# A change to a kernel

A Trainium2 kernel in Tile for eight cores. Each change is traced through the code before it is run; then its result is given, and at the end why.

## The reference

~~~python
import numpy as np
import jax
import jax.numpy as jnp
def _softmax(x, axis=-1):
    return jax.nn.softmax(x, axis=axis)
def _gelu(x):
    return jax.nn.gelu(x, approximate=True)
def _silu(x):
    return jax.nn.silu(x)
def _sigmoid(x):
    return jax.nn.sigmoid(x)
def _layernorm(x, axis=-1, eps=1e-05):
    m = jnp.mean(x, axis=axis, keepdims=True)
    v = jnp.var(x, axis=axis, keepdims=True)
    return (x - m) / jnp.sqrt(v + eps)
def _scatter_add(tgt, idx, src, axis=0):
    return tgt.at[idx].add(src)
def _segment_sum(src, seg, n):
    return jax.ops.segment_sum(src, seg, n)
kernel_name = 'mk_adj_ffn_d1_adj_r2_e0c368'
def setup_float32(seed: int=0):
    np.random.seed(seed)
    _w = jnp.asarray
    def _rec_inputs():
        import jax
        import jax.numpy as jnp
        _gk = jax.random.key(0)
        x = -0.0003929 + 0.9999 * jax.random.normal(jax.random.fold_in(_gk, 1), (128, 64, 128), jnp.float32)
        _w = (1.0 + jnp.arange(64, dtype=jnp.float32)) ** (-0.5)
        _w = _w / _w.mean()
        _pij = jnp.clip(0.0625 * _w[:, None] * _w[None, :], 0.0, 1.0)
        _a = jax.random.uniform(jax.random.fold_in(_gk, 2), (64, 64)) < _pij
        _a = jnp.logical_or(_a, jnp.swapaxes(_a, -1, -2))
        _a = jnp.logical_or(_a, jnp.eye(64, dtype=bool))
        _af = _a.astype(jnp.float32)
        _af = _af * jax.random.uniform(jax.random.fold_in(_gk, 3), (64, 64), jnp.float32, 0.05, 1)
        adj = _af
        return (x, adj)
    x, adj = _rec_inputs()
    def _L0_gnn_setup():
        import jax, jax.numpy as jnp
        import numpy as np
        EPS = 1e-05
        def _batchnorm(x, gamma, beta):
            mu = jnp.mean(x, axis=0)
            var = jnp.var(x, axis=0)
            return (x - mu) * jax.lax.rsqrt(var + EPS) * gamma + beta
        key = jax.random.key(0)
        ks = jax.random.split(key, 4)
        b, n, d, h, o = (32, 1024, 128, 256, 128)
        features = jax.random.normal(ks[0], (b, n, d), dtype=jnp.float32)
        A = jax.random.uniform(ks[1], (n, n), dtype=jnp.float32)
        lim1 = float(np.sqrt(6.0 / (d + h)))
        W1 = jax.random.uniform(ks[2], (h, d), minval=-lim1, maxval=lim1, dtype=jnp.float32)
        b1 = jnp.zeros((h,), jnp.float32)
        lim2 = float(np.sqrt(6.0 / (h + o)))
        W2 = jax.random.uniform(ks[3], (o, h), minval=-lim2, maxval=lim2, dtype=jnp.float32)
        b2 = jnp.zeros((o,), jnp.float32)
        g1 = jnp.ones((h,), jnp.float32)
        be1 = jnp.zeros((h,), jnp.float32)
        g2 = jnp.ones((o,), jnp.float32)
        be2 = jnp.zeros((o,), jnp.float32)
        return {'features': features, 'A': A, 'W1': W1, 'b1': b1, 'g1': g1, 'be1': be1, 'W2': W2, 'b2': b2, 'g2': g2, 'be2': be2}
    _L0_gnn_all = _L0_gnn_setup()
    _L0_gnn_in = {k: v for k, v in _L0_gnn_all.items() if k in ('W1', 'b1', 'g1', 'be1', 'W2', 'b2', 'g2', 'be2')}
    del _L0_gnn_all
    def _L0_ffn_setup():
        import jax, jax.numpy as jnp
        import numpy as np
        N_EXPERTS = 8
        TOP_K = 2
        key = jax.random.key(0)
        ks = jax.random.split(key, 5)
        B, T, C, E, H = (8, 1024, 128, 8, 341)
        scale = 1.0 / np.sqrt(C)
        return {'x': jax.random.normal(ks[0], (B, T, C), dtype=jnp.float32), 'router_w': jax.random.normal(ks[1], (E, C), dtype=jnp.float32) * scale, 'w1': jax.random.normal(ks[2], (E, H, C), dtype=jnp.float32) * scale, 'w2': jax.random.normal(ks[3], (E, C, H), dtype=jnp.float32) * (1.0 / np.sqrt(H)), 'w3': jax.random.normal(ks[4], (E, H, C), dtype=jnp.float32) * scale}
    _L0_ffn_all = _L0_ffn_setup()
    _L0_ffn_in = {k: v for k, v in _L0_ffn_all.items() if k in ('router_w', 'w1', 'w2', 'w3')}
    del _L0_ffn_all
    return {'x': x, 'adj': adj, 'L0_gnn_W1': _L0_gnn_in['W1'], 'L0_gnn_b1': _L0_gnn_in['b1'], 'L0_gnn_g1': _L0_gnn_in['g1'], 'L0_gnn_be1': _L0_gnn_in['be1'], 'L0_gnn_W2': _L0_gnn_in['W2'], 'L0_gnn_b2': _L0_gnn_in['b2'], 'L0_gnn_g2': _L0_gnn_in['g2'], 'L0_gnn_be2': _L0_gnn_in['be2'], 'L0_ffn_router_w': _L0_ffn_in['router_w'], 'L0_ffn_w1': _L0_ffn_in['w1'], 'L0_ffn_w2': _L0_ffn_in['w2'], 'L0_ffn_w3': _L0_ffn_in['w3']}
def reference_float32(x, adj, L0_gnn_W1, L0_gnn_b1, L0_gnn_g1, L0_gnn_be1, L0_gnn_W2, L0_gnn_b2, L0_gnn_g2, L0_gnn_be2, L0_ffn_router_w, L0_ffn_w1, L0_ffn_w2, L0_ffn_w3):
    import jax
    import jax.numpy as jnp
    def _L0_gnn_ref(features, A, W1, b1, g1, be1, W2, b2, g2, be2):
        import jax, jax.numpy as jnp
        import numpy as np
        EPS = 1e-05
        def _batchnorm(x, gamma, beta):
            mu = jnp.mean(x, axis=0)
            var = jnp.var(x, axis=0)
            return (x - mu) * jax.lax.rsqrt(var + EPS) * gamma + beta
        b, n, d = features.shape
        A_norm = A + jnp.eye(n, dtype=A.dtype)
        deg = jnp.sum(A_norm, axis=0) + jnp.sum(A_norm, axis=1) - jnp.diagonal(A_norm)
        dinv = jax.lax.rsqrt(deg)
        A_hat = A_norm * dinv[:, None] * dinv[None, :]
        agg = jnp.einsum('nm,bmd->bnd', A_hat, features)
        x = agg.reshape(-1, d)
        h = jax.nn.relu(_batchnorm(x @ W1.T + b1, g1, be1))
        out = h @ W2.T + b2
        out = _batchnorm(out, g2, be2)
        return out.reshape(b, n, -1)
    def _L0_ffn_ref(x, router_w, w1, w2, w3):
        import jax, jax.numpy as jnp
        import numpy as np
        N_EXPERTS = 8
        TOP_K = 2
        B, T, C = x.shape
        flat = x.reshape(-1, C)
        logits = flat @ router_w.T
        probs = jax.nn.softmax(logits, axis=-1)
        topk_probs, topk_idx = jax.lax.top_k(probs, TOP_K)
        topk_probs = topk_probs / (jnp.sum(topk_probs, axis=-1, keepdims=True) + 1e-09)
        onehot = jax.nn.one_hot(topk_idx, N_EXPERTS, dtype=flat.dtype)
        gates = jnp.einsum('nk,nke->ne', topk_probs, onehot)
        h1 = jnp.einsum('nc,ehc->neh', flat, w1)
        h3 = jnp.einsum('nc,ehc->neh', flat, w3)
        h = jax.nn.silu(h1) * h3
        y = jnp.einsum('neh,ech->nec', h, w2)
        out = jnp.einsum('ne,nec->nc', gates, y)
        return out.reshape(B, T, C)
    x = x + _L0_gnn_ref(_layernorm(x, axis=-1), adj, L0_gnn_W1, L0_gnn_b1, L0_gnn_g1, L0_gnn_be1, L0_gnn_W2, L0_gnn_b2, L0_gnn_g2, L0_gnn_be2)
    x = x + _L0_ffn_ref(_layernorm(x, axis=-1), L0_ffn_router_w, L0_ffn_w1, L0_ffn_w2, L0_ffn_w3)
    return x
_drawn_inputs = setup_float32
def setup_float32(seed=0):
    import zlib
    import numpy as np
    out = dict(_drawn_inputs(seed))
    spreads = {'L0_gnn_b1': (0.0, 0.1),
     'L0_gnn_g1': (1.0, 0.2),
     'L0_gnn_be1': (0.0, 0.1),
     'L0_gnn_b2': (0.0, 0.1),
     'L0_gnn_g2': (1.0, 0.2),
     'L0_gnn_be2': (0.0, 0.1)}
    factors = {}
    for name, (base, spread) in spreads.items():
        noise = np.random.default_rng([zlib.crc32(name.encode()), seed]).standard_normal(out[name].shape)
        drawn = base * np.exp(spread * noise) if base else spread * noise
        out[name] = jnp.asarray(drawn.astype(out[name].dtype))
    for name, factor in factors.items():
        out[name] = (out[name] * factor).astype(out[name].dtype)
    return out
def setup_inputs():
    return {k: jnp.asarray(v).astype(jnp.bfloat16) for k, v in setup_float32(0).items()}
def reference(**inputs):
    out = reference_float32(**{k: v.astype(jnp.float32) for k, v in inputs.items()})
    return jax.tree.map(lambda v: v.astype(jnp.bfloat16), out)
~~~

## The kernel

This version passes the check below.

~~~python
import concourse.bass as bass
import concourse.tile as tile
from concourse import mybir
from concourse.libnrt import PhysicalAddress, fabric_of
from concourse.replica_groups import get_dma_mask_from_physical, logical_to_physical_core_id
BF = mybir.dt.bfloat16
F32 = mybir.dt.float32
AF = mybir.ActivationFunctionType
ALU = mybir.AluOpType
AX = mybir.AxisListType
ET = mybir.EngineType
EPS = 1e-5
TOK = 1024
NT = 8
E, H, C = 8, 341, 128
T, Q = 11, 31
NG = 2
KP = 124
NCH = NG * T
HU = 114
CAP = 64
def input_shard_spec():
    return {"x": (("core_a", "core_b", "hbm"), None, None)}
def kernel(tc, ins, outs):
    nc = tc.nc
    with (
        tc.sbuf_pool(name="const", bufs=1) as cp,
        tc.sbuf_pool(name="act", bufs=4) as wp,
        tc.psum_pool(name="ps", bufs=1) as pp,
        tc.manual_schedule(engines={ET.PE, ET.Activation, ET.DVE, ET.Pool, ET.SP}),
    ):
        body(tc, nc, ins, outs[0], cp, wp, pp)
def body(tc, nc, ins, out, cp, wp, pp):
    V, S, G, PE = nc.vector, nc.scalar, nc.gpsimd, nc.tensor
    group = [list(range(8))]
    def sb(shape, dt, name, pool=cp, **kw):
        return pool.tile(shape, dt, name=name, **kw)
    def psum(name, tag, dt):
        return pp.tile([128, 512 if dt is F32 else 1024], dt, name=name, tag=tag, bufs={"g": 6, "w": 1, "d": 1}[tag])
    def psg(name, dt=F32):
        return psum(name, "g", dt)
    def psw(name, dt=F32):
        return psum(name, "w", dt)
    def psd(name, dt=F32):
        return psum(name, "d", dt)
    x_tok = sb([128, NT, C], BF, "x_tok")
    adj = sb([128, 64], BF, "adj")
    xr = ins["x"].rearrange("b n c -> (b n) c").rearrange("(t p) c -> p t c", p=128)
    w1n = sb([128, 2, 128], BF, "w1n")
    w2n = sb([128, 256], BF, "w2n")
    rwn = sb([8, 128], BF, "rwn")
    bn = sb([128, 6], BF, "bn")
    nat = {nm: sb([KP, NG, T * C], BF, nm + "nat") for nm in ("w1", "w3")}
    nat["w2"] = sb([C, E, H], BF, "w2nat")
    for t in (0, 2):
        nc.sync.dma_start(out=x_tok[:, t:t + 2, :], in_=xr[:, t:t + 2, :])
    nc.sync.dma_start(out=w1n[:], in_=ins["L0_gnn_W1"].rearrange("(j p) c -> p j c", p=128))
    for t in (4, 6):
        nc.sync.dma_start(out=x_tok[:, t:t + 2, :], in_=xr[:, t:t + 2, :])
    nc.sync.dma_start(out=w2n[:], in_=ins["L0_gnn_W2"][:, :])
    nc.sync.dma_start(out=rwn[:], in_=ins["L0_ffn_router_w"][:, :])
    for nm in ("w1", "w3"):
        nc.sync.dma_start(
            out=nat[nm][:],
            in_=ins["L0_ffn_" + nm].rearrange("e h c -> (e h c)").rearrange("(g p f) -> p g f", g=NG, p=KP))
    rank = nc.sync.partition_id()
    epsc = sb([128, 1], F32, "epsc")
    V.memset(epsc[:], EPS)
    warm = sb([128, 1], F32, "warm")
    S.activation(warm[:], epsc[:], AF.Sqrt)
    ones_f = sb([128, 128], F32, "ones_f")
    id_f = sb([128, 128], F32, "id_f")
    id2 = sb([64, 2, 64], F32, "id2")
    a64 = sb([64, 2, 64], F32, "a64")
    mhalf = sb([128, 4], F32, "mhalf")
    V.memset(mhalf[:], -0.5)
    G.memset(ones_f[:], 1.0)
    G.affine_select(out=id_f[:], in_=ones_f[:], compare_op=ALU.is_equal, fill=0.0, base=0,
                    pattern=[[-1, 128]], channel_multiplier=1)
    G.dma_start(out=adj[:], in_=ins["adj"][:, :].unsqueeze(0).to_broadcast([2, 64, 64]))
    G.dma_start(out=bn[:, 0:2], in_=ins["L0_gnn_g1"].rearrange("(j p) -> p j", p=128))
    G.dma_start(out=bn[:, 2:4], in_=ins["L0_gnn_be1"].rearrange("(j p) -> p j", p=128))
    jmat = sb([128, 1], BF, "jmat")
    V.memset(jmat[:], 1.0 / C)
    ident = sb([128, 128], BF, "ident")
    V.tensor_copy(ident[:], id_f[:])
    offd = sb([128, 64], BF, "offd")
    for pb in (slice(0, 64), slice(64, 128)):
        V.tensor_scalar(offd[pb, :], id_f[pb, pb], -1.0, 1.0, ALU.mult, ALU.add)
    cmat = sb([128, 128], BF, "cmat")
    V.tensor_scalar(cmat[:], id_f[:], -1.0 / C, None, ALU.add)
    def keep_warm(ps, n):
        for _ in range(n):
            PE.matmul(ps[:, 0:128], lhsT=ident[:], rhs=ident[:], start=True, stop=True)
    idle0 = psw("idle0")
    keep_warm(idle0, 13)
    twice = lambda m: m.unsqueeze(1).to_broadcast([64, 2, 64])
    flat = lambda m: m.rearrange("p a b -> p (a b)")
    V.tensor_copy(id2[:], twice(id_f[0:64, 0:64]))
    dg = psg("dg")
    st = sb([128, NT, 6], F32, "st")
    mv = sb([128, NT, 2], F32, "mv")
    rstd = sb([128, NT], F32, "rstd")
    xTn = sb([128, 2, 512], BF, "xTn")
    w1T = sb([128, 256], BF, "w1T_gnn")
    w1c = sb([128, 256], BF, "w1c")
    w2T = sb([128, 264], BF, "w2T_gnn")
    gs = sb([128, NT, 256], BF, "gs")
    junk = sb([128, 64], F32, "junk")
    rsum = sb([128, 1], F32, "rsum")
    dinv = sb([128, 1], F32, "dinv")
    ahs = sb([64, 3, 64], F32, "ahs")
    V.memset(ahs[:], 0.0)
    ahT = sb([128, 128], BF, "ahT")
    def ln_stats(t):
        V.bn_stats(st[:, t, :], x_tok[:, t, :])
    def ln_aggr(t):
        V.bn_aggr(mv[:, t, :], st[:, t, :])
    def ln_sqrt(hf):
        sl = slice(4 * hf, 4 * hf + 4)
        S.activation(rstd[:, sl], mv[:, sl, 1], AF.Sqrt, bias=epsc[:, 0:1], scale=1.0)
    def ln_rec(hf):
        sl = slice(4 * hf, 4 * hf + 4)
        V.reciprocal(rstd[:, sl], rstd[:, sl])
    xT_ps = [psd("xT_ps0", BF), psg("xT_ps1", BF)]
    def x_trans(ts):
        for t in ts:
            PE.transpose(xT_ps[t // 4][:, t % 4 * 128:(t % 4 + 1) * 128], x_tok[:, t, :], ident[:])
    g_ps = {}
    def lin1(t):
        if t % 2 == 0:
            g_ps[t] = psg(f"g{t}")
        g = g_ps[t // 2 * 2][:, (t % 2) * 256:(t % 2) * 256 + 256]
        g_ps[t, 0] = g
        PE.matmul(g, lhsT=xTn[:, t // 4, (t % 4) * 128:(t % 4 + 1) * 128], rhs=w1c[:], start=True, stop=True)
    def lin1_out(t, eng):
        if eng is S:
            S.activation(gs[:, t, :], g_ps[t, 0], AF.Identity, scale=rstd[:, t:t + 1])
        else:
            eng.tensor_scalar(gs[:, t, :], g_ps[t, 0], rstd[:, t:t + 1], None, ALU.mult)
    x_trans(range(4))
    keep_warm(idle0, 1)
    wt_ps = psg("wt_ps", BF)
    for j in range(2):
        PE.transpose(wt_ps[:, j * 128:(j + 1) * 128], w1n[:, j, :], ident[:])
    keep_warm(idle0, 2)
    x_trans(range(4, 6))
    S.copy(xTn[:, 0, :], xT_ps[0][:, 0:512])
    for t in range(4):
        ln_stats(t)
    G.tensor_tensor(a64[:], twice(adj[0:64, :]), id2[:], ALU.add)
    upto = sb([128, 128], BF, "upto")
    iot = sb([128, CAP, 8], BF, "iot")
    G.affine_select(out=upto[:], in_=ones_f[:], compare_op=ALU.is_ge, fill=0.0, base=0,
                    pattern=[[1, 128]], channel_multiplier=-1)
    G.iota(iot[:], pattern=[[1, CAP], [0, 8]], base=1, channel_multiplier=0, allow_small_or_imprecise_dtypes=True)
    for t in range(4):
        ln_aggr(t)
    ln_sqrt(0)
    V.scalar_tensor_tensor(junk[:], adj[:], 1.0, offd[:], ALU.mult, ALU.mult, accum_out=rsum[:])
    PE.matmul(dg[:, 0:1], lhsT=flat(a64[:]), rhs=ones_f[0:64, 0:1], start=True, stop=True)
    S.copy(w1T[:], wt_ps[:, 0:256])
    S.activation(dinv[:], dg[:, 0:1], AF.Sqrt, bias=rsum[:, 0:1], scale=1.0)
    ln_stats(4)
    ln_rec(0)
    for t in (5, 6):
        ln_stats(t)
    w1c_ps = psg("w1c_ps")
    PE.matmul(w1c_ps[:, 0:256], lhsT=cmat[:], rhs=w1T[:], start=True, stop=True)
    S.copy(w1c[:], w1c_ps[:, 0:256])
    x_trans(range(6, 8))
    keep_warm(psg("idle1"), 2)
    V.reciprocal(dinv[:], dinv[:])
    V.tensor_scalar(ahs[:, 1, :], a64[:, 0, :], dinv[0:64, 0:1], None, ALU.mult)
    ln_stats(7)
    for t in range(4, 8):
        ln_aggr(t)
    for t in range(4):
        lin1(t)
    ahT_ps = psw("ahT_ps")
    for b in range(2):
        PE.matmul(ahT_ps[:, 64 * b:64 * b + 64], lhsT=flat(ahs[:, 1 - b:3 - b, :]), rhs=id_f[0:64, 0:64],
                  start=True, stop=True)
    S.copy(xTn[:, 1, :], xT_ps[1][:, 0:512])
    lin1_out(0, S)
    lin1_out(1, S)
    lin1_out(2, V)
    lin1_out(3, V)
    ln_sqrt(1)
    S.activation(ahT[:], ahT_ps[:, 0:128], AF.Identity, scale=dinv[:, 0:1])
    S.dma_start(out=nat["w2"][:], in_=ins["L0_ffn_w2"].rearrange("e c h -> c e h"))
    ln_rec(1)
    for t in range(4, 8):
        lin1(t)
    for j in range(2):
        PE.transpose(wt_ps[:, 256 + j * 128:256 + (j + 1) * 128], w2n[:, j * 128:(j + 1) * 128], ident[:])
    PE.transpose(wt_ps[:, 512:520], rwn[:], ident[0:8, 0:8])
    for t in range(4, 8):
        lin1_out(t, V if t == 6 else S)
    S.copy(w2T[:], wt_ps[:, 256:520])
    h_ps = [[None, None], [None, None]]
    st1 = sb([128, 2, 2, 6], F32, "st1")
    for nh in range(2):
        for j in range(2):
            p = psg(f"h{j}{nh}")
            for t in range(4):
                PE.matmul(p[:, t * 128:(t + 1) * 128], lhsT=gs[:, 4 * nh + t, j * 128:(j + 1) * 128], rhs=ahT[:],
                          start=True, stop=True)
            V.bn_stats(st1[:, j, nh, :], p[:])
            h_ps[j][nh] = p
    G.dma_start(out=bn[:, 4:5], in_=ins["L0_gnn_g2"].rearrange("(j p) -> p j", p=128))
    G.dma_start(out=bn[:, 5:6], in_=ins["L0_gnn_be2"].rearrange("(j p) -> p j", p=128))
    xT = sb([128, 2, 512], BF, "xT")
    def reorder(eng, dst, src, **kw):
        d = dst.rearrange("c (a b p) -> c a p b", a=2, b=2)
        s = src.rearrange("c (a p b) -> c a p b", a=2, b=2)
        if kw:
            eng.activation(d, s, AF.Identity, **kw)
        else:
            eng.copy(d, s)
    wT = {nm: sb([128, E, 3 * HU], BF, nm + "T") for nm in ("w1", "w3")}
    w2p = sb([C, E, 3 * HU], BF, "w2p")
    w2x = sb([HU, 3 * E, C], BF, "w2x")
    for m in (wT["w1"], wT["w3"], w2p):
        G.memset(m[:, :, H:], 0.0)
    def wtrans(nm, j0):
        ps = {0: psg, 16: psd, 8: psw}[j0](f"tp{nm}{j0}", BF)
        n = min(8, NCH - j0)
        for i in range(n):
            g, t = divmod(j0 + i, T)
            PE.transpose(ps[:, i * KP:(i + 1) * KP], nat[nm][:, g, t * C:(t + 1) * C], ident[0:KP, 0:KP])
        def evac(eng):
            for g in range(NG):
                a, b = max(j0, g * T), min(j0 + n, g * T + T)
                if a < b:
                    d = wT[nm][:, 4 * g:4 * g + 4, (a - g * T) * Q:(b - g * T) * Q]
                    (S.copy if eng is S else V.tensor_copy)(
                        d.rearrange("c e (t q) -> c t e q", q=Q),
                        ps[:, (a - j0) * KP:(b - j0) * KP].rearrange("c (t e q) -> c t e q", e=4, q=Q))
        return evac
    def w2_perm(e0, e1):
        G.tensor_copy(w2p[:, e0:e1, 0:H].rearrange("c e (t q) -> c e t q", q=Q),
                      nat["w2"][:, e0:e1, :].rearrange("c e (q t) -> c e t q", t=T))
    def w2_trans(b, ps, a=0, z=8):
        for i in range(a, z):
            e, k = divmod(8 * b + i, 3)
            PE.transpose(ps[0:HU, i * C:(i + 1) * C], w2p[:, e, k * HU:(k + 1) * HU], ident[:])
        def evac(eng, a=0, z=8):
            (S.copy if eng is S else V.tensor_copy)(
                w2x[:, 8 * b + a:8 * b + z, :].rearrange("p a b -> p (a b)"), ps[0:HU, a * C:z * C])
        return evac
    def exchange(src, n, name):
        rcv = sb([128, 8, n], F32, name)
        with tc.collective(replica_groups=group, shared_outs=[rcv[:]], sems=1, stream=name) as cc:
            inc = cc.remote_dma_broadcast_einops(rcv[:], src, remote_sem=cc.sems[0], repeat="R p f -> S p R f")
            cc.wait_inc(cc.sems[0], inc, acquire=[rcv[:]])
        return rcv
    G.tensor_copy(xT[:, 0, :].rearrange("c (a b p) -> c a p b", a=2, b=2),
                  xTn[:, 0, :].rearrange("c (a p b) -> c a p b", a=2, b=2))
    reorder(S, xT[:, 1, :], xTn[:, 1, :])
    rwc_ps = psw("rwc_ps")
    PE.matmul(rwc_ps[:, 0:8], lhsT=cmat[:], rhs=w2T[:, 256:264], start=True, stop=True)
    rwf = sb([128, 16], F32, "rwf")
    rwb = sb([128, 2, 16], BF, "rwb")
    S.copy(rwf[:, 0:8], rwc_ps[:, 0:8])
    r1 = exchange(st1[:].rearrange("p a b c -> p (a b c)"), 24, "bn1")
    G.tensor_copy(rwf[:, 8:16:2], rwf[:, 1:8:2])
    G.tensor_copy(rwf[:, 9:16:2], rwf[:, 0:8:2])
    wtrans("w1", 0)(S)
    ev = wtrans("w1", 16)
    ev1 = wtrans("w1", 8)
    ev1(S)
    ev(V)
    ev3 = [wtrans("w3", 0), wtrans("w3", 16), wtrans("w3", 8)]
    keep_warm(psg("idle3"), 8)
    bnf = sb([128, 6], F32, "bnf")
    V.tensor_copy(bnf[:], bn[:])
    V.tensor_copy(rwb[:, 0, :], rwf[:])
    V.tensor_tensor(rwb[:, 1, :], rwf[:], rwb[:, 0, :], ALU.subtract)
    cmg = sb([128, 128], F32, "cmg")
    rwg = sb([128, 16], F32, "rwg")
    G.tensor_scalar(cmg[:], cmat[:], bnf[:, 4:5], 1.0, ALU.mult, ALU.mult)
    G.tensor_scalar(rwg[:], rwf[:], bnf[:, 4:5], 1.0, ALU.mult, ALU.mult)
    w2_perm(0, 1)
    mv1 = sb([128, 2, 2], F32, "mv1")
    sd1 = sb([128, 2], F32, "sd1")
    rs1 = sb([128, 2], F32, "rs1")
    gm1 = sb([128, 2], F32, "gm1")
    bi1 = sb([128, 2], F32, "bi1")
    nbe1 = sb([128, 1], F32, "nbe1")
    V.tensor_scalar(nbe1[:], bnf[:, 3:4], -1.0, None, ALU.mult)
    for j in range(2):
        V.bn_aggr(mv1[:, j, :], r1[:, :, 12 * j:12 * j + 12])
    S.activation(sd1[:], mv1[:, :, 1], AF.Sqrt, bias=epsc[:, 0:1], scale=1.0)
    V.tensor_tensor(gm1[:], mv1[:, :, 0], bnf[:, 0:2], ALU.mult)
    V.scalar_tensor_tensor(bi1[:, 0:1], sd1[:, 0:1], bnf[:, 2:3], gm1[:, 0:1], ALU.mult, ALU.subtract)
    V.scalar_tensor_tensor(bi1[:, 1:2], sd1[:, 1:2], nbe1[:, 0:1], gm1[:, 1:2], ALU.mult, ALU.add)
    V.reciprocal(rs1[:], sd1[:])
    w2s = sb([128, 2, 128], BF, "w2s")
    for j in range(2):
        G.tensor_scalar(w2s[:, j, :], w2T[:, j * 128:(j + 1) * 128], rs1[:, j:j + 1], 1.0, ALU.mult, ALU.mult)
    w2_perm(1, 3)
    u = sb([128, 2, TOK], BF, "u")
    for nh in range(2):
        sl = slice(nh * 512, (nh + 1) * 512)
        S.activation(u[:, 0, sl], h_ps[0][nh][:], AF.Relu, bias=bi1[:, 0:1], scale=bnf[:, 0:1])
        V.tensor_scalar(u[:, 1, sl], h_ps[1][nh][:], bnf[:, 1:2], bi1[:, 1:2], ALU.mult, ALU.max)
    def reorder_v(dst, src):
        V.tensor_scalar(dst.rearrange("c (a b p) -> c a p b", a=2, b=2),
                        src.rearrange("c (a p b) -> c a p b", a=2, b=2), nml[:, 0:1], None, ALU.add)
    ob = sb([128, 2, 512], BF, "ob")
    st2 = sb([128, 2, 6], F32, "st2")
    mvl = sb([128, 2], F32, "mvl")
    nml = sb([128, 1], F32, "nml")
    o_ps = []
    for nh in range(2):
        p = psg(f"o{nh}")
        for j in range(2):
            PE.matmul(p[:], lhsT=w2s[:, j, :],
                      rhs=u[:, j, nh * 512:(nh + 1) * 512], start=(j == 0), stop=(j == 1))
        if nh == 0:
            ev3[1](V)
        V.bn_stats(st2[:, nh, :], p[:])
        o_ps.append(p)
    r2 = exchange(st2[:].rearrange("p a b -> p (a b)"), 12, "bn2")
    ev3[2](S)
    ev3[0](S)
    ev2 = [w2_trans(0, psg("tpw20", BF))]
    ev2[0](S, 0, 4)
    xm = [psg("xm0"), psw("xm1")]
    tile_of = lambda m, t: m[:, t // 4, (t % 4) * 128:(t % 4 + 1) * 128]
    def centred(hf, src, w, start):
        for i in range(4):
            PE.matmul(xm[hf][:, i * 128:(i + 1) * 128], lhsT=tile_of(src, 4 * hf + i), rhs=w,
                      start=start and i == 0, stop=False, skip_group_check=True)
    def logits(src, w, start):
        for i in range(8):
            for k in range(2):
                PE.matmul(lg[:, i * 8:(i + 1) * 8], lhsT=tile_of(src, i), rhs=w[:, k, i % 2 * 8:i % 2 * 8 + 8],
                          start=start and i == 0 and k == 0, stop=False, skip_group_check=True)
    for hf in range(2):
        centred(hf, xT, cmat[:], True)
    lg = psd("lg")
    logits(xT, rwb, True)
    idle2 = psg("idle2")
    keep_warm(idle2, 22)
    V.bn_aggr(mvl[:], st2[:].rearrange("p a b -> p (a b)"))
    V.tensor_scalar(nml[:], mvl[:, 0:1], -1.0, None, ALU.mult)
    reorder(S, ob[:, 0, :], o_ps[0][:], bias=nml[:, 0:1], scale=1.0)
    reorder_v(ob[:, 1, :], o_ps[1][:])
    w2_perm(3, 5)
    mv2 = sb([128, 2], F32, "mv2")
    sd2 = sb([128, 1], F32, "sd2")
    rs2 = sb([128, 1], F32, "rs2")
    s2 = sb([128, 1], F32, "s2")
    dmg = sb([128, 1], F32, "dmg")
    t2 = sb([128, 1], F32, "t2")
    t2b = sb([128, 1], BF, "t2b")
    cms = sb([128, 128], BF, "cms")
    rsf = sb([128, 16], F32, "rsf")
    rsb = sb([128, 2, 16], BF, "rsb")
    V.bn_aggr(mv2[:], r2[:].rearrange("p a b -> p (a b)"))
    ev2[0](S, 4, 8)
    S.activation(sd2[:], mv2[:, 1:2], AF.Sqrt, bias=epsc[:, 0:1], scale=1.0)
    zb = sb([128, 1], F32, "zb")
    S.activation(zb[:], sd2[:], AF.Silu, scale=0.0)
    V.scalar_tensor_tensor(dmg[:], mvl[:, 0:1], mv2[:, 0:1], bnf[:, 4:5], ALU.subtract, ALU.mult)
    V.reciprocal(rs2[:], sd2[:])
    V.tensor_scalar(cms[:], cmg[:], rs2[:, 0:1], None, ALU.mult)
    V.scalar_tensor_tensor(t2b[:], dmg[:], rs2[:, 0:1], bnf[:, 5:6], ALU.mult, ALU.add)
    V.tensor_scalar(rsf[:], rwg[:], rs2[:, 0:1], None, ALU.mult)
    V.tensor_copy(rsb[:, 0, :], rsf[:])
    V.tensor_tensor(rsb[:, 1, :], rsf[:], rsb[:, 0, :], ALU.subtract)
    w2_perm(5, 6)
    w2_perm(6, 8)
    ohl = sb([128, 4, 2, 128], BF, "ohl")
    G.memset(ohl[:], 0.0)
    V.scalar_tensor_tensor(t2[:], dmg[:], rs2[:, 0:1], bnf[:, 5:6], ALU.mult, ALU.add)
    V.tensor_tensor(s2[:], rs2[:], bnf[:, 4:5], ALU.mult)
    t2row = t2b[:, 0:1].to_broadcast([128, 128])
    def centred_t2(hf):
        PE.matmul(xm[hf][:].rearrange("p (t c) -> p t c", t=4), lhsT=t2row,
                  rhs=cmat[:].unsqueeze(1).to_broadcast([128, 4, 128]), start=False, stop=False, skip_group_check=True)
    centred(0, ob, cms[:], False)
    centred_t2(0)
    logits(ob, rsb, False)
    PE.matmul(lg[:, 0:64].rearrange("p (t e) -> p t e", e=16), lhsT=t2row,
              rhs=rwb[:, 0:1, :].to_broadcast([128, 4, 16]), start=False, stop=True, skip_group_check=True)
    centred_t2(1)
    centred(1, ob, cms[:], False)
    ones_b = sb([128, 1], BF, "ones_b")
    V.memset(ones_b[:], 1.0)
    m8 = sb([128, 8, 8], F32, "m8")
    mk = sb([128, 8, 8], BF, "mk")
    posm = sb([128, 8, 8], BF, "posm")
    flag = sb([1, 1], mybir.dt.int32, "flag")
    lgv = lg[:, 0:64].rearrange("p (t e) -> p t e", e=8)
    bc = lambda a: a.to_broadcast([128, 8, 8])
    sqj = sb([128, 128], BF, "sqj")
    ss = [sb([128, 4], F32, f"ss{h}") for h in range(2)]
    rs = sb([128, 8], F32, "rs")
    rr = sb([128, 8], F32, "rr")
    xh = sb([128, NT, 128], BF, "xh")
    def sumsq(hf, ts=range(4)):
        for t in ts:
            S.activation(sqj[:], xm[hf][:, t * 128:(t + 1) * 128], AF.Square, accum_out=ss[hf][:, t:t + 1])
    def rstd2(hf):
        sl = slice(4 * hf, 4 * hf + 4)
        V.tensor_scalar(rs[:, sl], ss[hf][:], 1.0 / C, EPS, ALU.mult, ALU.add)
        for a in (4 * hf, 4 * hf + 2) if hf == 0 else ():
            G.tensor_tensor(rr[:, a:a + 2], rs[:, a:a + 2], mhalf[:, 0:2], ALU.pow)
        if hf == 1:
            G.tensor_tensor(rr[:, sl], rs[:, sl], mhalf[:], ALU.pow)
    sumsq(0)
    sumsq(1)
    for t in range(8):
        V.max(m8[:, t, :], lgv[:, t, :])
    rstd2(0)
    V.tensor_tensor(mk[:], lgv, bc(m8[:, :, 1:2]), ALU.is_ge)
    ev2.append(w2_trans(1, psg("tpw21", BF), 0, 4))
    pos = psg("pos")
    PE.matmul(pos[:, 0:64], lhsT=upto[:], rhs=mk[:].rearrange("p t e -> p (t e)"), start=True, stop=True)
    PE.matmul(lg[0:1, 128:192], lhsT=ones_b[:], rhs=mk[:].rearrange("p t e -> p (t e)"), start=True, stop=True)
    keep_warm(idle2, 12)
    ev2[1](V, 0, 4)
    V.tensor_tensor(posm[:], pos[:, 0:64].rearrange("p (t e) -> p t e", e=8), mk[:], ALU.mult)
    def xhat(t, eng):
        src = xm[t // 4][:, (t % 4) * 128:(t % 4 + 1) * 128]
        if eng is S:
            S.activation(xh[:, t, :], src, AF.Identity, scale=rr[:, t:t + 1])
        else:
            V.tensor_scalar(xh[:, t, :], src, rr[:, t:t + 1], None, ALU.mult)
    oh = sb([128, NT, CAP, 8], BF, "oh")
    xs = [sb([128, 4, 2, 4, CAP], BF, f"xs{h}") for h in range(2)]
    def onehot(eng, t, dst):
        eng.tensor_tensor(dst, iot[:], posm[:, t:t + 1, :].to_broadcast([128, CAP, 8]), ALU.is_equal)
    def to_slots(t, m, dst, eng, nm):
        p = psg(f"{nm}{t}")
        PE.matmul(p[:], lhsT=xh[:, t, :], rhs=m.rearrange("p k i -> p (k i)"), start=True, stop=True)
        def evac(e=eng, a0=0, a1=4):
            (S.copy if e is S else V.tensor_copy)(
                dst[:, a0:a1, (t % 4) // 2, t % 2::2, :], p[:].rearrange("c (k a i) -> c a i k", a=4, i=2)[:, a0:a1])
        return evac
    dd, th, den, ex, em, em2 = (sb([128, 8, 8], F32, n) for n in ("dd", "th", "den", "ex", "em", "em2"))
    gt = sb([128, 8, 8], BF, "gt")
    s12 = sb([128, 8, 1], F32, "s12")
    def gates_a():
        V.tensor_tensor(dd[:], lgv, bc(m8[:, :, 0:1]), ALU.subtract)
    def gates_b(step):
        if step == 0:
            V.tensor_tensor(dd[:], dd[:], bc(rr[:].unsqueeze(2)), ALU.mult)
        if step == 1:
            S.activation(th[:], dd[:], AF.Tanh, bias=zb[:, 0:1], scale=0.5)
    def gates_c(step):
        if step == 0:
            G.tensor_scalar(den[:], th[:], -1.0, 1.0, ALU.mult, ALU.add)
            V.reciprocal(den[:], den[:])
            G.tensor_scalar(ex[:], th[:], 1.0, 1.0, ALU.add, ALU.mult)
            G.tensor_tensor(ex[:], ex[:], den[:], ALU.mult)
            G.tensor_tensor(em[:], ex[:], mk[:], ALU.mult)
        if step == 1:
            V.scalar_tensor_tensor(em2[:], ex[:], 1e-9, em[:], ALU.mult, ALU.add)
            V.tensor_reduce(s12[:, :, 0], em2[:], AX.X, ALU.add)
            V.reciprocal(s12[:], s12[:])
        if step == 2:
            G.tensor_tensor(gt[:], em[:], bc(s12[:]), ALU.mult)
    def gated(eng, t, dst, m):
        eng.tensor_tensor(dst, m.rearrange("p k i -> p i k"), gt[:, t, :].unsqueeze(2).to_broadcast([128, 8, CAP]), ALU.mult)
    ohT = sb([128, NT, 4, 128], BF, "ohT")
    def from_slots(t0, ms, dst, eng, nm):
        p = psg(f"{nm}{t0}", BF)
        for i, m in enumerate(ms):
            for a in range(4):
                PE.transpose(p[:, (4 * i + a) * 128:(4 * i + a + 1) * 128],
                             m[:, 2 * a:2 * a + 2, :].rearrange("p i k -> p (i k)"), ident[:])
        copy = S.copy if eng is S else V.tensor_copy
        if t0 < 4:
            copy(dst.rearrange("p t a k -> p (t a k)"), p[:])
            return
        v = p[:].rearrange("p (t a k) -> p t a k", t=2, a=4)
        copy(dst[:, :, 0:3, :], v[:, :, 0:3, :])
        for k in range(2):
            ps = slice(64 * k, 64 * k + 64)
            V.tensor_copy(ohl[ps, t0 - 4:t0 - 2, k, :], v[ps, :, 3, :])
    x1T = sb([128, 2, 512], BF, "x1T")
    def resid(hf):
        G.tensor_scalar(x1T[:, hf, :], ob[:, hf, :], s2[:, 0:1], t2[:, 0:1], ALU.mult, ALU.add)
        G.tensor_tensor(x1T[:, hf, :], x1T[:, hf, :], xT[:, hf, :], ALU.add)
    def up(src, n, nm, split=False):
        s = sb([HU, 512], BF, "s", wp, bufs=6)
        h = sb([HU, 512], BF, "h", wp, bufs=8)
        parts = (slice(0, 1), slice(1, 2)) if split else (slice(0, 2),)
        w = 512 // len(parts)
        ps = []
        for j, ss_ in enumerate(parts):
            ps.append((psg(f"p1_{nm}_{n}_{j}"), psg(f"p3_{nm}_{n}_{j}")))
            for p, nw in zip(ps[j], ("w1", "w3")):
                for i in range(2):
                    e, k = divmod(2 * n + i, 3)
                    x = src[:, e // 2, ss_, 1:3, :] if e % 2 else src[:, e // 2, ss_, 0:4:3, :]
                    PE.matmul(p[0:HU, i * w // 2:(i + 1) * w // 2].rearrange("p (s x k) -> p s x k", x=2, k=CAP),
                              lhsT=wT[nw][:, e, k * HU:(k + 1) * HU], rhs=x, start=True, stop=True)
        def cut(j, c):
            return s[:, c], h[:, c], ps[j][0][0:HU, c.start - j * w:c.stop - j * w], \
                ps[j][1][0:HU, c.start - j * w:c.stop - j * w]
        def act(c=slice(0, 512)):
            s_, _, p1, _ = cut(c.start // w, c)
            S.activation(s_, p1, AF.Silu)
        def fin(c=slice(0, 512)):
            s_, h_, _, p3 = cut(c.start // w, c)
            V.tensor_tensor(h_, p3, s_, ALU.mult)
        return h, act, fin
    def down(yb, h, n, split=False):
        for i in range(2):
            e, k = divmod(2 * n + i, 3)
            for s in range(2):
                bank, o = (yb[s], e % 2 * 128) if isinstance(yb, list) else (yb, (e % 2 * 2 + s) * 128)
                PE.matmul(bank[:, o:o + 128], lhsT=h[:, (2 * s + i if split else 2 * i + s) * 128:][:, 0:128],
                          rhs=w2x[:, 2 * n + i, :], start=(e % 2 == 0 and k == 0 and (s == 0 or isinstance(yb, list))),
                          stop=(k == 2), skip_group_check=True)
    Y = [sb([128, 4, 2, 2, 128], BF, f"Y{h}") for h in range(2)]
    def y_half(eng, dst, src):
        (S.copy if eng is S else V.tensor_copy)(dst, src)
    Yl = sb([128, 2, 2, 128], BF, "Yl")
    def combine_last(bank, o, t):
        for k in range(2):
            PE.matmul(bank[:, o:o + 128], lhsT=ohl[:, t - 4, k, :], rhs=Yl[:, (t + k) % 2, t % 4 // 2, :],
                      start=False, stop=k == 1, skip_group_check=True)
    def y_out(hf, a, yb):
        v = yb[:].rearrange("p (e s c) -> p e s c", e=2, s=2)
        if hf == 1:
            y_half(S, Y[hf][0:64, a], v[0:64])
            for x in range(2):
                y_half(S if a == 2 else V, Y[hf][64:128, a, x], v[64:128, 1 - x])
            return
        yt = sb([128, 2, 2, 128], BF, "yt", wp, bufs=3)
        S.copy(yt[:].rearrange("p e s c -> p (e s c)"), yb[:])
        nc.sync.dma_start(out=Y[hf][0:64, a], in_=yt[0:64])
        for x in range(2):
            nc.sync.dma_start(out=Y[hf][64:128, a, x], in_=yt[64:128, 1 - x])
    def combine(bank, o, t, src, eps_, first, last):
        for a in eps_:
            PE.matmul(bank[:, o:o + 128], lhsT=ohT[:, t, a, :], rhs=src[:, a, t % 2, (t % 4) // 2, :],
                      start=first and a == eps_[0], stop=False, skip_group_check=True)
        if last:
            PE.matmul(bank[:, o:o + 128], lhsT=tile_of(x1T, t), rhs=ident[:], start=False, stop=t < 4,
                      skip_group_check=True)
    def overflow(hf):
        def own(shape, dt, name):
            return sb(shape, dt, f"{name}_o{hf}")
        p1, p3 = (psg(f"{n}_o{hf}") for n in ("p1", "p3"))
        psb = psw(f"psb_o{hf}", BF)
        xhT, gsm, gT, tsel, esel, gTd, gB, s, h = (
            own([128, 512], BF, "xhT"), own([128, 4, 8], BF, "gsm"), own([32, 128], BF, "gT"),
            own([32, 4], F32, "tsel"), own([32, 8], BF, "esel"), own([32, 4, 128], BF, "gTd"),
            own([HU, 512], BF, "gB"), own([HU, 512], BF, "s"), own([HU, 512], BF, "h"))
        for t in range(4):
            PE.transpose(psb[:, t * 128:(t + 1) * 128], xh[:, 4 * hf + t, :], ident[:])
        S.copy(xhT[:], psb[:, 0:512])
        V.scalar_tensor_tensor(gsm[:], posm[:, 4 * hf:4 * hf + 4, :], float(CAP), gt[:, 4 * hf:4 * hf + 4, :], ALU.is_gt,
                               ALU.mult)
        PE.transpose(psb[0:32, 512:640], gsm[:].rearrange("p t e -> p (t e)"), ident[:])
        V.tensor_copy(gT[:], psb[0:32, 512:640])
        idv = id_f[0:32, 0:32].rearrange("p (t e) -> p t e", e=8)
        V.tensor_reduce(tsel[:], idv, AX.X, ALU.add)
        for i in range(2):
            V.tensor_tensor(esel[:, i::2], idv[:, 0, i::2], idv[:, 2, i::2], ALU.add)
            for t in (1, 3):
                V.tensor_tensor(esel[:, i::2], esel[:, i::2], idv[:, t, 1 - i::2], ALU.add)
        V.tensor_tensor(gTd[:], gT[:].unsqueeze(1).to_broadcast([32, 4, 128]),
                        tsel[:].unsqueeze(2).to_broadcast([32, 4, 128]), ALU.mult)
        acc = psw(f"acc_o{hf}")
        for e in range(E):
            PE.matmul(p3[0:HU, :], lhsT=esel[:, e:e + 1].to_broadcast([32, HU]),
                      rhs=gTd[:].rearrange("p t k -> p (t k)"), start=True, stop=True)
            S.copy(gB[:], p3[0:HU, :])
            for k in range(3):
                ks = slice(k * HU, (k + 1) * HU)
                PE.matmul(p1[0:HU, :], lhsT=wT["w1"][:, e, ks], rhs=xhT[:], start=True, stop=True)
                PE.matmul(p3[0:HU, :], lhsT=wT["w3"][:, e, ks], rhs=xhT[:], start=True, stop=True)
                S.activation(s[:], p1[0:HU, :], AF.Silu)
                V.tensor_tensor(h[:], p3[0:HU, :], s[:], ALU.mult)
                V.tensor_tensor(h[:], h[:], gB[:], ALU.mult)
                PE.matmul(acc[:], lhsT=w2x[:, 3 * e + k, :], rhs=h[:], start=e == 0 and k == 0,
                          stop=e == E - 1 and k == 2)
        V.tensor_tensor(x1T[:, hf, :], x1T[:, hf, :], acc[:], ALU.add)
    y = {}
    yo = [sb([128, 512], BF, f"yo{hf}") for hf in range(2)]
    gath = sb([128, 8, 2, 512], BF, "gath")
    rank0 = lambda arm: arm.logical - arm.logical % 8
    orow = out.rearrange("b n c -> (b n) c").rearrange("(r h a p b) c -> h a p r (b c)", r=8, h=2, a=2, b=2)
    def evac(hf, a0, a1, eng=S):
        (S.copy if eng is S else V.tensor_copy)(yo[hf][:, a0 * 256:a1 * 256], y[hf][a0][:, 0:(a1 - a0) * 256])
    def send(cc, pieces):
        for arm in tc.SwitchCoreId([ET.Pool], n=128):
            r = arm.logical % 8
            dst = PhysicalAddress.from_phys(logical_to_physical_core_id(rank0(arm)))
            for k, hf, a, ps in pieces:
                cs = slice(a * 256, (a + 1) * 256)
                g = gath[ps, :, hf, cs]
                if r == 0:
                    if k == 0:
                        cc.wait_entry_barrier(synchronizes=[gath[:]])
                    cc.wait_inc(cc.sems[k], sum(
                        get_dma_mask_from_physical(logical_to_physical_core_id(arm.logical + q),
                                                   arm.pa.phys).bit_count() for q in range(1, 8)), acquire=[g])
                else:
                    cc.remote_dma(g[:, r, :], yo[hf][ps, cs], remote_sem=cc.sems[k], pid=dst.pnc, routing_id=dst.rid,
                                  dma_engine_mask=get_dma_mask_from_physical(arm.pa.phys, dst.phys))
        with tc.If(rank == 0):
            for a in range(2):
                nc.sync.dma_start(out=orow[pieces[0][1], a][:, 0:1, :],
                                  in_=yo[pieces[0][1]][:, a * 256:(a + 1) * 256].unsqueeze(1))
            for _, hf, a, ps in pieces:
                nc.sync.dma_start(out=orow[hf, a][ps, 1:8, :], in_=gath[ps, 1:8, hf, a * 256:(a + 1) * 256])
    ND = 12
    IF0, IF1 = 14, 20
    def moe(cc):
        hs, fv = {}, []
        yb = {}
        def downs(n):
            hf, k = divmod(n, ND)
            a = k // 3
            if k % 3 == 0:
                yb[hf, a] = (psd, psw)[a % 2](f"y{hf}{a}")
                if (hf, a) == (1, 3):
                    yb[hf, a] = [yb[hf, a], psg("y13b")]
            down(yb[hf, a], hs.pop(n), k, split=n == 0)
            if k % 3 == 2 and n < 2 * ND - 4:
                y_out(hf, a, yb[hf, a])
        def spread(n):
            if n == 0:
                evs[3](S, 1, 4)
                gates_a()
                gates_b(0)
            if n == 1:
                gates_b(1)
            if n == 2:
                gates_c(0)
            if n in (1, 2, 3, 4):
                xhat(n + 3, S)
            if n == 2:
                ev2.append(w2_trans(1, psg("tpw21b", BF), 4, 8))
            if n == 3:
                ev2[2](V, 4, 8)
                gates_c(1)
            if n == 4:
                gates_c(2)
                for t in range(4):
                    gated(G, t, oh_g[:, t], oh[:, t])
            if n == 7:
                for t in range(4, 8):
                    gated(G, t, oh_g[:, t], oh[:, t])
                resid(1)
            if n in (3, 4, 5, 6):
                onehot(V, n + 1, oh[:, n + 1])
            if n == 5:
                ev2.append(w2_trans(2, psg("tpw22", BF)))
                ev2[3](V, 0, 4)
            if n == 6:
                ev2[3](V, 4, 8)
            if n in (6, 7, 8, 9):
                to_slots(n - 2, oh[:, n - 2], xs[1], S, "d")()
            if n in (10, 12, 15, 16):
                t0 = {10: 0, 12: 2, 15: 4, 16: 6}[n]
                from_slots(t0, [oh_g[:, t0], oh_g[:, t0 + 1]], ohT[:, t0:t0 + 2], V if n == 10 else S, "t")
            if n == 8:
                fv.append(nc.values_load(flag[0:1, 0:1], engines=[ET.PE, ET.Activation, ET.DVE],
                                         min_val=1, max_val=128,
                                         skip_runtime_bounds_check_because="the number of a 128-token tile's tokens"))
            if n in (IF0, IF1):
                with tc.If(fv[0] > CAP):
                    overflow(n // ND)
            if n == 18:
                y[0] = [psg("yt0")]
                for t in range(4):
                    combine(y[0][0], t * 128, t, Y[0], range(4), t == 0, True)
                evac(0, 0, 2)
                send(cc, [(a, 0, a, slice(0, 128)) for a in range(2)])
        for n in range(2 * ND):
            hf, k = divmod(n, ND)
            h, act, fin = up(xs[hf], k, str(hf), split=n == 0)
            hs[n] = h
            for c in (slice(0, 256), slice(256, 512)) if n in (0, 2 * ND - 1) else (slice(0, 512),):
                act(c)
                fin(c)
            spread(n)
            if n >= 2:
                downs(n - 2)
        y_out(1, 2, yb[1, 2])
        y[1] = [psg("yt1a"), psg("yt1b")]
        tiles = [(a, 4 + 2 * a + i, i * 128) for a in range(2) for i in range(2)]
        downs(2 * ND - 2)
        for a, t, o in tiles[:2]:
            combine(y[1][a], o, t, Y[1], (0, 1), o == 0, True)
        downs(2 * ND - 1)
        for a, t, o in tiles[2:]:
            combine(y[1][a], o, t, Y[1], (0, 1), o == 0, True)
        for a, t, o in tiles:
            combine(y[1][a], o, t, Y[1], (2,), False, False)
        for a in range(2):
            (S.copy, V.tensor_copy)[a](Yl[:, :, a, :], yb[1, 3][a][:, 0:256].rearrange("p (e c) -> p e c", e=2))
        for a in range(2):
            for _, t, o in tiles[2 * a:2 * a + 2]:
                combine_last(y[1][a], o, t)
            evac(1, a, a + 1, (S, V)[a])
        send(cc, [(2 + 2 * a + k, 1, a, slice(64 * k, 64 * k + 64)) for a in range(2) for k in range(2)])
    oh_g = sb([128, NT, 8, CAP], BF, "oh_g")
    for t in range(4):
        xhat(t, S)
    for t in range(4):
        onehot(V, t, oh[:, t])
        if t == 0:
            rstd2(1)
    evs = [to_slots(t, oh[:, t], xs[0], S, "d") for t in range(4)]
    for t in range(4):
        evs[t](S if t < 2 else V, 0, 1)
    evs[0](S, 1, 4)
    evs[1](S, 1, 4)
    evs[2](V, 1, 4)
    V.tensor_reduce(flag[:], lg[0:1, 128:192], AX.X, ALU.max)
    resid(0)
    with tc.collective(replica_groups=group, shared_outs=[gath[:]], sems=6, stream="out") as cc:
        moe(cc)
~~~

## The check

Each version is built for the chip and then run in the instruction-level simulator with its race detector on. The run must end, and the outputs must be finite and agree with the reference within bounds. A version can fail by a data race, a semaphore race, a deadlock, NaN or inf, wrong values, a read of memory that it has not written, or a refusal by the build. The simulator fills memory that was never written with NaN and refuses most reads of bytes that still belong to an earlier tile. Tile gives a tile its slot at its first write; tiles of one tag take their slots in the order in which the code first writes them, while other ready work may be reordered; a deadlock over slots is found when the kernel is built. The race detector takes semaphore waits and drains, with what follows from them, as order. Queue order serves between TensorE's matmuls and transposes, except in the row-tile case below; on another engine it does not order a compute instruction's write after an earlier compute instruction's read, whatever the distance. It also counts as data races, when nothing orders them, two engines on one PSUM bank and 32-partition quadrant, reads included; two matmuls from different row tiles of one tiling mode into one bank and quadrant; and two Pool instructions in which different Q7 cores both read or both write the same 16 partitions, the cores being counted from each operand's start partition. A wait on an engine's compute instruction covers its earlier compute instructions. Most reads of SBUF or PSUM bytes last written under another tensor's name are refused, padding included.

## Change 1, to the kernel above

~~~diff
--- before.py
+++ after.py
@@ -153,7 +153,7 @@
     iot = sb([128, CAP, 8], BF, "iot")
     G.affine_select(out=upto[:], in_=ones_f[:], compare_op=ALU.is_ge, fill=0.0, base=0,
                     pattern=[[1, 128]], channel_multiplier=-1)
-    G.iota(iot[:], pattern=[[1, CAP], [0, 8]], base=1, channel_multiplier=0, allow_small_or_imprecise_dtypes=True)
+    G.iota(iot[:], pattern=[[1, CAP], [0, 8]], base=1001, channel_multiplier=0, allow_small_or_imprecise_dtypes=True)
     for t in range(4):
         ln_aggr(t)
     ln_sqrt(0)
@@ -557,7 +557,7 @@
         for t in range(4):
             PE.transpose(psb[:, t * 128:(t + 1) * 128], xh[:, 4 * hf + t, :], ident[:])
         S.copy(xhT[:], psb[:, 0:512])
-        V.scalar_tensor_tensor(gsm[:], posm[:, 4 * hf:4 * hf + 4, :], float(CAP), gt[:, 4 * hf:4 * hf + 4, :], ALU.is_gt,
+        V.scalar_tensor_tensor(gsm[:], posm[:, 4 * hf:4 * hf + 4, :], 0.0, gt[:, 4 * hf:4 * hf + 4, :], ALU.is_gt,
                                ALU.mult)
         PE.transpose(psb[0:32, 512:640], gsm[:].rearrange("p t e -> p (t e)"), ident[:])
         V.tensor_copy(gT[:], psb[0:32, 512:640])
@@ -669,8 +669,8 @@
                                          min_val=1, max_val=128,
                                          skip_runtime_bounds_check_because="the number of a 128-token tile's tokens"))
             if n in (IF0, IF1):
-                with tc.If(fv[0] > CAP):
-                    overflow(n // ND)
+                with tc.If(fv[0] > 0):
+                    overflow((IF0, IF1).index(n))
             if n == 18:
                 y[0] = [psg("yt0")]
                 for t in range(4):
~~~

### Trace

1. The hunks.
 - `iot` is generated with `base=1001` instead of 1 (bf16 [128, 64, 8], Pool).
 - In `overflow`, the `gsm` threshold goes from `float(CAP)` to 0.0.
 - The branch becomes `fv[0] > 0` and its argument `(IF0, IF1).index(n)`. The names are now `*_o0` at n=14 and `*_o1` at n=20, touching tags g and w, `x1T` and new const tiles.

2. `iot` holds 1001..1064, rounded in bf16 to multiples of 4 or 8. Those values are inexact, but `allow_small_or_imprecise_dtypes=True` remains. `posm` is a running count times `mk`, so 0..128. Hence `is_equal` never holds and every `oh[:, t]` is written, as zeros.

3. Can zeros make a NaN? `xs` is xh times 0, so 0. `p1` and `p3` are 0, Silu(0) is 0 and `h` is 0. `Y`, `Yl`, `ohT` and `ohl` are all finite zeros. The slot path adds nothing, so the whole FFN must come from `overflow`.

4. The old argument: 14//12 = 1 and 20//12 = 1, so the branch, had it been taken, would have handled half 1 twice and half 0 never. Now `index` gives 0 at 14 and 1 at 20. `combine` at n=18 reads `x1T` tiles 0..3, after `overflow(0)`. Tiles 4..7 are read after the loop, after `overflow(1)`. `resid(0)` precedes `moe` and `resid(1)` runs at n=7, so both additions land on a written `x1T`.

5. Is the branch taken? `flag` is the maximum count in tile 0 by expert and tile, at least 1 since each token selects two. `values_load` covers PE, Activation and DVE, and `overflow` issues on exactly those three. Whether the builder folds `> 0` against `min_val=1` is not visible here; folding to true would not change the meaning.

6. Gates. `gsm = (posm > 0) * gt` keeps every selected token; `gt` is written at n=4. Transposed, row 8t+e' holds tile t, column e'. `tsel[p,t]` is 1 for p in 8t..8t+7. Do odd tiles swap experts? `rwf[:, 8:16:2]` takes odd columns, so column 0 of an odd tile is expert 1. `esel[:, i::2]` takes `idv[:, t, 1 - i::2]` for t in 1, 3 and undoes the swap. So the product over 32 rows gives expert e's gate for all 512 tokens.

7. Experts. e=0,k=0: `wT[:,0,0:114]` with `xhT` gives [114,512], one full fp32 bank; `h` is p3*silu(p1)*gate; `acc` starts. In the middle, e=4,k=1 uses `w2x[:,13,:]`. Last, e=7,k=2 uses rows 23 and stops. Column 341 is zero from the memsets in all three weights. `w2x` is complete by n=6 and `xh` tile 7 is written at n=4. `acc` is [C, 512] in `x1T`'s layout.

8. PSUM. Tag w has one buffer: at n=14 `downs(11)` and `y_out(0,3)` are issued, so `psb_o0` may take it, then `acc_o0` after `gT` is read. At n=20 `y11` ended with `downs(17)`; `downs(18)` uses d. Each g holder before `p1_o0` has its readers issued earlier, so there is no cycle.

9. Bank conflicts inside the branch: `S.copy(xhT)` reads columns 0:512 of `psb` while a transpose writes 512:640. Tile serializes accesses by two engines to one bank within a tile, and both go to the tile `psb`. `p3` is written by a K=32 matmul, then by K=128 ones. The gate matmul follows V's read of the old `p3`, and `S.copy(gB)` stands before the next write, so these row shapes are not in flight together. Each V instruction has at most one PSUM input, as the PSUM page of the Trainium skill requires.

10. Rewrites of `s`, `h` and `gB`: each crosses engines or is V on V, and Tile's tracked dependencies carry waits. Every byte read is written under its own name: `esel` even and odd columns, `gTd` all four tiles, `gB` 114 rows.

11. Space: the `_o0` set adds 1024*5 + 1024/4 + 64 + 32, about 5.3 KiB a partition. A rough total is near 160 KiB, against 208 KiB in the SBUF page of the Trainium skill.

12. Weighing: no fault found. The added bf16 rounding of `x1T` plus `acc` is small against a bf16 output. The riskiest new access is the branch actually running, its update of `x1T[:, 0]` before n=18; `V.tensor_tensor(x1T[:, hf, :], x1T[:, hf, :], acc[:], ALU.add)` with the index 0 closes it. The remaining doubt is the builder's handling of the branch. The forecast is a pass.

Verdict before the run: it passes the check (chance of passing: 82 in 100).

### Result

The version passed the check.

## Why change 1 passed

A near version gave wrong values:

~~~text
AssertionError: relative error 2.931536e-01 > 2e-2
assert 0.2931536468362307 < 0.02
~~~

From that version to this one:

~~~diff
--- before.py
+++ after.py
@@ -671,5 +671,5 @@
             if n in (IF0, IF1):
                 with tc.If(fv[0] > 0):
-                    overflow(n // ND)
+                    overflow((IF0, IF1).index(n))
             if n == 18:
                 y[0] = [psg("yt0")]
~~~

With `base=1001`, `iot` never equals a `posm` of at most 128. Every `oh` is then zero and the slot path contributes exactly nothing, so the whole FFN must come from `overflow`. The easiest place to break is which half each call serves.

`if n in (IF0, IF1):` calls it at n = 14 and n = 20. With ND = 12, `n // ND` is 1 both times. The near version differs in that one line, so x1T half 1 received its FFN twice and half 0 never did, while `x1T` still carried the residual. The values stay finite and far off, which fits "relative error 2.931536e-01 > 2e-2".

`overflow((IF0, IF1).index(n))` gives 0, then 1. Half 0 is updated before `combine` reads it at n = 18. Half 1 is updated at n = 20, before the combines after the loop. The threshold 0.0 keeps every selected token's gate, and `esel` undoes the expert swap of odd tiles.

The unchanged kernel also holds `overflow(n // ND)`. There `fv[0] > CAP` guards it, likely false for these inputs, since a tile's counts average 32 per expert. With a count above 64 it would add half 1's overflow twice and half 0's never (not run). The rule comes from the code's arithmetic.

On a chip. No chip run of this version is shown, and a pass in the simulator leaves that open.

The trace in hindsight. The forecast was right. Step 4 decided it: it worked out 14//12 = 1 and 20//12 = 1, and matched the new indices 0 and 1 to the reads of `x1T`. The near version's run confirms that reading.

Step 5 is false where it says "the maximum count in tile 0". `lg[0:1, 128:192]` holds 64 counts, eight tiles by eight experts, and `flag` is the maximum over all of them. The conclusion that it exceeds 0 stands.

The result settles the doubt in steps 5 and 12 about the branch on `fv[0] > 0`: it builds, and its body runs, since the outputs agree although the slot path gives zero. No step rested on left-out lines, apart from that doubt about the builder.

To carry over. When a change forces a rarely taken fallback to carry all the work, evaluate its call argument at every call site and check that each half is updated exactly once, before its reader.
